# Start-up reordering on TensorE and VectorE, a fifth PSUM bank for the gate/up ring, and related moves of value-buffer clearing, score scaling and weight loads

A Trainium2 kernel in raw Bass, reviewed for correctness before it was run.

## The reference

~~~python
import numpy as np
import jax
import jax.numpy as jnp
def _softmax(x, axis=-1):
    return jax.nn.softmax(x, axis=axis)
def _gelu(x):
    return jax.nn.gelu(x, approximate=True)
def _silu(x):
    return jax.nn.silu(x)
def _sigmoid(x):
    return jax.nn.sigmoid(x)
def _layernorm(x, axis=-1, eps=1e-05):
    m = jnp.mean(x, axis=axis, keepdims=True)
    v = jnp.var(x, axis=axis, keepdims=True)
    return (x - m) / jnp.sqrt(v + eps)
def _scatter_add(tgt, idx, src, axis=0):
    return tgt.at[idx].add(src)
def _segment_sum(src, seg, n):
    return jax.ops.segment_sum(src, seg, n)
kernel_name = 'mk_adaln_d1_jaxref_r8_5775f3'
def setup_inputs(seed: int=0):
    np.random.seed(seed)
    _w = jnp.asarray
    def _L0_attn_setup():
        import jax, jax.numpy as jnp
        import numpy as np
        DT = 1.0
        N_HEAD = 16
        key = jax.random.key(seed)
        ks = jax.random.split(key, 10)
        B, T, D = (2, 256, 128)
        s = 1.0 / np.sqrt(D)
        return {'x': jax.random.normal(ks[0], (B, T, D), dtype=jnp.float32), 'Wq': jax.random.uniform(ks[1], (D, D), jnp.float32, -s, s), 'bq': jnp.zeros((D,), jnp.float32), 'Wk': jax.random.uniform(ks[2], (D, D), jnp.float32, -s, s), 'bk': jnp.zeros((D,), jnp.float32), 'Wv': jax.random.uniform(ks[3], (D, D), jnp.float32, -s, s), 'bv': jnp.zeros((D,), jnp.float32), 'Wo': jax.random.uniform(ks[4], (D, D), jnp.float32, -s, s), 'bo': jnp.zeros((D,), jnp.float32), 'alpha': jnp.float32(0.01)}
    _L0_attn_in = _L0_attn_setup()
    def _L0_ffn_setup():
        import jax, jax.numpy as jnp
        import numpy as np
        B, S, D = (2, 256, 128)
        E, K, F = (16, 2, 64)
        FS = 128
        key = jax.random.key(seed)
        ks = jax.random.split(key, 8)
        def w(k, shape, fan_in):
            return jax.random.normal(k, shape, jnp.float32) / np.sqrt(fan_in).astype(np.float32)
        return {'x': jax.random.normal(ks[0], (B, S, D), jnp.float32), 'Wr': w(ks[1], (D, E), D), 'Wg': w(ks[2], (E, D, F), D), 'Wu': w(ks[3], (E, D, F), D), 'Wd': w(ks[4], (E, F, D), F), 'Sg': w(ks[5], (D, FS), D), 'Su': w(ks[6], (D, FS), D), 'Sd': w(ks[7], (FS, D), FS)}
    _L0_ffn_in = _L0_ffn_setup()
    _L0_c = _w((lambda *s: np.random.randn(*s).astype(np.float32) * 0.05)(8, 128))
    _L0_wmod = _w((lambda *s: np.random.randn(*s).astype(np.float32) * 0.05)(128, 6 * 128) * 128 ** (-0.5))
    _d = {'L0_attn_x': _L0_attn_in['x'], 'L0_attn_Wq': _L0_attn_in['Wq'], 'L0_attn_bq': _L0_attn_in['bq'], 'L0_attn_Wk': _L0_attn_in['Wk'], 'L0_attn_bk': _L0_attn_in['bk'], 'L0_attn_Wv': _L0_attn_in['Wv'], 'L0_attn_bv': _L0_attn_in['bv'], 'L0_attn_Wo': _L0_attn_in['Wo'], 'L0_attn_bo': _L0_attn_in['bo'], 'L0_attn_alpha': _L0_attn_in['alpha'], 'L0_ffn_Wr': _L0_ffn_in['Wr'], 'L0_ffn_Wg': _L0_ffn_in['Wg'], 'L0_ffn_Wu': _L0_ffn_in['Wu'], 'L0_ffn_Wd': _L0_ffn_in['Wd'], 'L0_ffn_Sg': _L0_ffn_in['Sg'], 'L0_ffn_Su': _L0_ffn_in['Su'], 'L0_ffn_Sd': _L0_ffn_in['Sd'], 'L0_c': _L0_c, 'L0_wmod': _L0_wmod}
    _x0 = _d['L0_attn_x']
    _d['L0_attn_x'] = jax.random.normal(jax.random.fold_in(jax.random.key(seed), 1), (8, 256, 128), dtype=_x0.dtype)
    del _x0
    return _d
def reference(L0_attn_x, L0_attn_Wq, L0_attn_bq, L0_attn_Wk, L0_attn_bk, L0_attn_Wv, L0_attn_bv, L0_attn_Wo, L0_attn_bo, L0_attn_alpha, L0_ffn_Wr, L0_ffn_Wg, L0_ffn_Wu, L0_ffn_Wd, L0_ffn_Sg, L0_ffn_Su, L0_ffn_Sd, L0_c, L0_wmod):
    def _L0_attn_ref(x, Wq, bq, Wk, bk, Wv, bv, Wo, bo, alpha):
        import jax, jax.numpy as jnp
        import numpy as np
        DT = 1.0
        N_HEAD = 16
        B, T, D = x.shape
        H = N_HEAD
        hd = D // H
        scale = hd ** (-0.5)
        q = (x @ Wq.T + bq).reshape(B, T, H, hd)
        k = (x @ Wk.T + bk).reshape(B, T, H, hd)
        v = (x @ Wv.T + bv).reshape(B, T, H, hd)
        scores = jnp.einsum('bqhd,bkhd->bhqk', q, k) * scale
        idx = jnp.arange(T)
        lag = jnp.abs(idx[:, None] - idx[None, :]).astype(jnp.float32)
        decay = jnp.exp(-alpha * lag * DT)
        scores = scores * decay
        attn = jax.nn.softmax(scores, axis=-1)
        out = jnp.einsum('bhqk,bkhd->bqhd', attn, v).reshape(B, T, D)
        return out @ Wo.T + bo
    def _L0_ffn_ref(x, Wr, Wg, Wu, Wd, Sg, Su, Sd):
        import jax, jax.numpy as jnp
        import numpy as np
        B, S, D = (2, 256, 128)
        E, K, F = (16, 2, 64)
        FS = 128
        b, s, d = x.shape
        T = b * s
        xf = x.reshape(T, d)
        shared = jax.nn.silu(xf @ Sg) * (xf @ Su) @ Sd
        probs = jax.nn.softmax(xf @ Wr, axis=-1)
        topk_p, topk_i = jax.lax.top_k(probs, K)
        n_exp = Wr.shape[1]
        cw = jnp.zeros((T, n_exp), x.dtype).at[jnp.arange(T)[:, None], topk_i].add(topk_p)
        def step(acc, ew):
            wg, wu, wd, c = ew
            y = jax.nn.silu(xf @ wg) * (xf @ wu) @ wd
            return (acc + y * c[:, None], None)
        routed, _ = jax.lax.scan(step, jnp.zeros_like(xf), (Wg, Wu, Wd, cw.T))
        return (routed + shared).reshape(b, s, d)
    x = L0_attn_x
    mod = (_silu(L0_c) @ L0_wmod).reshape(L0_c.shape[0], 6, 1, -1)
    sa, ca, ga, sb, cb, gb = (mod[:, 0], mod[:, 1], mod[:, 2], mod[:, 3], mod[:, 4], mod[:, 5])
    ga = (2 * (ga >= 0) - 1) * jnp.maximum(jnp.abs(ga), 0.25)
    gb = (2 * (gb >= 0) - 1) * jnp.maximum(jnp.abs(gb), 0.25)
    h = _layernorm(x, axis=-1) * (1 + ca) + sa
    x = x + ga * _L0_attn_ref(h, L0_attn_Wq, L0_attn_bq, L0_attn_Wk, L0_attn_bk, L0_attn_Wv, L0_attn_bv, L0_attn_Wo, L0_attn_bo, L0_attn_alpha)
    h = _layernorm(x, axis=-1) * (1 + cb) + sb
    x = x + gb * _L0_ffn_ref(h, L0_ffn_Wr, L0_ffn_Wg, L0_ffn_Wu, L0_ffn_Wd, L0_ffn_Sg, L0_ffn_Su, L0_ffn_Sd)
    return x
_drawn_inputs = setup_inputs
def setup_inputs(seed=0):
    import zlib
    import numpy as np
    out = dict(_drawn_inputs(seed))
    spreads = {'L0_attn_bq': (0.0, 0.8),
     'L0_attn_bk': (0.0, 0.8),
     'L0_attn_bv': (0.0, 0.564),
     'L0_attn_bo': (0.0, 0.313)}
    factors = {'L0_attn_Wq': 8.0,
     'L0_attn_Wk': 8.0,
     'L0_attn_Wv': 8.0,
     'L0_attn_Wo': 3.802,
     'L0_ffn_Wr': 3.323,
     'L0_ffn_Wg': 3.324,
     'L0_ffn_Wu': 3.144,
     'L0_ffn_Wd': 3.139}
    for name, (base, spread) in spreads.items():
        noise = np.random.default_rng([zlib.crc32(name.encode()), seed]).standard_normal(out[name].shape)
        drawn = base * np.exp(spread * noise) if base else spread * noise
        out[name] = jnp.asarray(drawn.astype(out[name].dtype))
    for name, factor in factors.items():
        out[name] = (out[name] * factor).astype(out[name].dtype)
    return out
~~~

## The kernel before

This version passed the check below.

Parts that the change does not touch are left out, as marked.

~~~python
from contextlib import ExitStack
import numpy as np
import concourse.bass as bass
from concourse import mybir
F32 = mybir.dt.float32
F32R = mybir.dt.float32r
BF16 = mybir.dt.bfloat16
ALU = mybir.AluOpType
ACT = mybir.ActivationFunctionType
AX_X = mybir.AxisListType.X
P = 128
NB, SEQ, D = 8, 256, 128
HEADS, HD = 16, 8
E, FE, FS = 16, 64, 128
EPS = 1e-5
CHUNK = 512
NCHUNK = NB * SEQ // CHUNK
TT = CHUNK // P
BPC = CHUNK // SEQ
QUAD = 4
NG = HEADS // QUAD
STEPS = BPC * HEADS
QUADS = STEPS // QUAD
SLOTS = 4
VW, VD = 32, 9
NU = E * FE // P + FS // P
ROUTED = NU - 1
STACK = SLOTS * 16
PAIR = QUAD // 2
RING = 2 * QUAD
SB = QUAD
FR = 5
GU = 4
LAG_D = 5
NEG = -3.0e38
HUGE = 3.0e38
Q_HI, Q_LO, K_LO, K_HI = range(4)
SLOT_BLOCKS = ((Q_HI, K_HI), (Q_HI, K_LO), (Q_LO, K_HI), (Q_LO, K_LO))
SPLITS = ((0, 4), (0, 5), (0, 6), (1, 0), (1, 2), (1, 4), (2, 0), (2, 2), (2, 6))
W_Q, W_K, W_V, W_O = range(4)
B_Q, B_K, B_V, B_O = range(4)
SA, CA1, SB_, CB1, GA, GB = range(6)
GA_IN, SB_IN, CB_IN, GB_IN = range(2, 6)
def build(nc, x, x_t, c_t, w_first, v_first, w_attn, vecs, alpha, w_r, w_gu, w_d, w_mod, lag, ident, out):
    x_v = x.rearrange("(n p) d -> p n d", p=P)
    cw_dram = nc.dram_tensor("cw_dram", [NCHUNK, E, CHUNK], F32)
    with ExitStack() as ctx:
        def sb(name, shape, dt=F32):
            return ctx.enter_context(nc.sbuf_tensor(name, shape, dt))
        def sem(name):
            return ctx.enter_context(nc.semaphore(name))
# ... lines 52 to 96 left out
        struck = sb("struck", [P, TT, E + 8])
        ex, rz, zs = sb("ex", [P, TT, E]), sb("rz", [P, TT]), sb("zs", [P, TT])
        cw = sb("cw", [P, TT, E])
        cw_t = sb("cw_t", [E, CHUNK])
        cwb = sb("cwb", [P, ROUTED, CHUNK])
        act_hi = sb("act_hi", [P, FR, CHUNK], F32R)
        act_lo = sb("act_lo", [P, FR, CHUNK], F32R)
        bank = [ctx.enter_context(nc.psum_tensor(f"bank{i}", [P, CHUNK], F32)) for i in range(8)]
        ps_s, ps_t, ps_o, ps_m = bank[0:SB], bank[SB:SB + 2], bank[6], bank[7]
        ps_first = (*ps_t, ps_m, ps_o)
        ps_gu, ps_y = bank[0:GU], bank[GU:GU + 2]
        s = {n: sem(n) for n in (
            "ld_x0 ld_x0b ld_ct ld_id ld_vf ld_x xb_ok ld_mod ld_mod_b ld_first ld_attn ld_decay ld_ffn nalpha_ok decay_raw decay_ok silu_ok modt_mm modt_ok modb_mm modb_ok "
            "stats_a mv_a vare_a rstd_a xn_a lnt_a h_a warm_ok first_mm first_hi first_ok bo_mm bo_ok gate_a gate_b gate_c gate_ok gabo_ok vone_ok pool_init lg_init whi_ok wlo_ok "
            "stats_ok mv_ok vare_ok rstd_ok nmean_ok nmr_ok xn_ok lnt_done h_ok qk_mm qk_hi_ok qk_lo_ok v_mm v_ok "
            "s_done ttr_done nd_done t_done exp_done pv_done ot_ok c_done rs_ok norm_ok "
            "at_done at_ok wo_done rt_ok rx_done x2_ok stats2_ok mv2_ok vare2_ok rstd2_ok nmean2_ok nmr2_ok xn2_ok ln2t_done "
            "h2t_ok h2hi_ok h2lo_ok r_done lg_ok top_ok fill_ok ls_ok struck_ok ex_ok zs_ok rz_ok em_ok "
            "cw_ok cwt_done cwt_ok cw_out "
            "gate_done up_done silu_done mul_done act_ok ahi_ok alo_ok down_done "
            "y_added alo_last").split()}
        s_st = [sem(f"stacked{g}") for g in range(NG)]
# ... lines 119 to 139 left out
        def _(sp):
# ... lines 141 to 173 left out
                    sp.dma_start(cwb[k * FE:k * FE + FE, u, :],
                                 cw_dram[c, e:e + 1, :].to_broadcast([FE, CHUNK])).then_inc(s_cwb[u], 16)
            def out_of(c):
                cols = slice(c * CHUNK, c * CHUNK + CHUNK)
                sp.dma_start(out[:, cols], xt[:, cols]).then_inc(s_out, 16)
            for c in range(NCHUNK):
                for g in range(NG):
                    if c or g:
                        stack(c, g)
                    if c == 0 and g == 1:
                        for ap, dram in ((wr_sb[:], w_r), (wgu_sb[:], w_gu), (wd_sb[:], w_d)):
                            load(ap, dram, "ld_ffn")
                for k in {1: (0,), 2: (1,), NCHUNK - 1: (2, 3)}.get(c, ()):
                    sp.wait_ge(s["wlo_ok"], 2 * k + 2)
                    cols = slice(k * CHUNK, k * CHUNK + CHUNK)
                    sp.dma_start(xt[:, cols], x_t[:, cols]).then_inc(s_xt[k], 16)
            weights_out(0)
            sp.wait_ge(s["cw_out"], 16)
            for u in range(ROUTED):
# ... lines 193 to 211 left out
        def _(pool):
            nc.gpsimd.memset(nhalf[:], -0.5).then_inc(s["pool_init"], 1)
            nc.gpsimd.memset(lg[:], NEG).then_inc(s["lg_init"], 1)
            def rstd_of(c, mv_, var_, rstd_, nmean_, ready, mid, done, neg, shifted):
                pool.wait_ge(s[ready], c + 1)
                nc.gpsimd.tensor_scalar(var_[:], mv_[:, :, 1], 1.0, EPS, ALU.mult, ALU.add).then_inc(s[mid], 1)
                if c:
                    pool.wait_ge(s[shifted], c)
                nc.gpsimd.tensor_scalar(nmean_[:], mv_[:, :, 0], -1.0, None, ALU.mult).then_inc(s[neg], 1)
                pool.wait_ge(s[mid], c + 1)
                nc.gpsimd.tensor_tensor(rstd_[:], var_[:], nhalf[:], ALU.pow).then_inc(s[done], 1)
            def shift_of(c, nmean_, rstd_, nmr_, ready, mid, done):
                pool.wait_ge(s[ready], c + 1)
                pool.wait_ge(s[mid], c + 1)
                nc.gpsimd.tensor_tensor(nmr_[:], nmean_[:], rstd_[:], ALU.mult).then_inc(s[done], 1)
            def ln1(c):
                rstd_of(c, mv, var_e, rstd, nmean, "mv_ok", "vare_ok", "rstd_ok", "nmean_ok", "nmr_ok")
# ... lines 229 to 236 left out
            def negdiff(i, q):
                for n in range(QUAD * q, QUAD * q + QUAD):
                    if i == 0 and n == QUAD + 2:
                        ln1(1)
                    pool.wait_ge(s["ttr_done"], i * STEPS + n + 1)
                    for t in range(BPC):
                        last = nc.gpsimd.tensor_scalar(sc[:, n % RING, t, :], sc[:, n % RING, t, :], -1.0,
                                                       mx[:, n % RING, t:t + 1], ALU.mult, ALU.add)
                    last.then_inc(s["nd_done"], 1)
            def biased(c):
                pool.wait_ge(s_xt[c], 16)
                pool.wait_ge(s["gabo_ok"], 1)
                for b in range(BPC):
                    at = c * BPC + b
                    last = nc.gpsimd.tensor_scalar(seq_of(c, b), seq_of(c, b), 1.0, ga_bo[:, at:at + 1], ALU.mult, ALU.add)
                last.then_inc(s["xb_ok"], 1)
            def chunk(i):
                for q in range(QUADS):
# ... lines 255 to 257 left out
                    if q == 0 and 0 < i < NCHUNK - 1:
                        ln1(i + 1)
                    if q == (4 if i == NCHUNK - 1 else 6) and i:
                        ln2(i - 1)
            def root_first(tiles_, ready, mid, done):
                pool.wait_ge(s[ready], 1)
                nc.gpsimd.tensor_scalar(var_e[:, tiles_], mv[:, tiles_, 1], 1.0, EPS, ALU.mult, ALU.add).then_inc(s[mid], 1)
                pool.wait_ge(s[mid], 1)
                nc.gpsimd.tensor_tensor(rstd[:, tiles_], var_e[:, tiles_], nhalf[:, tiles_], ALU.pow).then_inc(s[done], 1)
            nc.gpsimd.memset(v_one[:, 0, :], 0.0).then_inc(s["pool_init"], 1)
            pool.wait_ge(s["pool_init"], 2)
            cells = v_one[:, 0, 0:TT * HEADS * VW].rearrange("p (a w) -> p a w", w=VW)
            nc.gpsimd.memset(cells[:, :, VD + HD:VD + HD + 1], 1.0).then_inc(s["vone_ok"], 1)
            root_first(slice(0, BPC), "mv_a", "vare_a", "rstd_a")
            root_first(slice(BPC, TT), "mv_ok", "vare_ok", "rstd_ok")
            nc.gpsimd.tensor_scalar(nmean[:], mv[:, :, 0], -1.0, None, ALU.mult).then_inc(s["nmean_ok"], 1)
            shift_of(0, nmean, rstd, nmr, "rstd_ok", "nmean_ok", "nmr_ok")
            for i in range(NCHUNK):
                chunk(i)
            for i in range(NCHUNK):
                for u in range(NU if i < NCHUNK - 1 else NU - 1):
                    pool.wait_ge(s["ahi_ok"], i * NU + u + 1)
                    nc.gpsimd.tensor_tensor(act_lo[:, (i * NU + u) % FR, :], act[:, (i * NU + u) % FR, :],
                                            act_hi[:, (i * NU + u) % FR, :].bitcast(F32), ALU.subtract).then_inc(s["alo_ok"], 1)
                    if i == 0 and u == 0:
                        biased(NCHUNK - 1)
                    if i == 0 and u == 7:
# ... lines 285 to 287 left out
        def _(act_e):
# ... lines 289 to 304 left out
            def qk_hi_of(c, i, ps):
                act_e.wait_ge(s["qk_mm"], c * 2 + i + 1)
                if c and i == 0:
                    act_e.wait_ge(s_st[NG - 1], c * STACK)
                nc.scalar.activation(qk[:, (Q_HI, K_HI)[i], :], ps[:], ACT.Identity,
                                     bias=vec_sb[:, (B_Q, B_K)[i]:(B_Q, B_K)[i] + 1],
                                     scale=1.0).then_inc(s["qk_hi_ok"], 1)
            def v_take(c, ps):
# ... lines 313 to 316 left out
                nc.scalar.activation(cells[:, :, VD:VD + HD], ps[:].rearrange("p (a d) -> p a d", d=HD),
                                     ACT.Copy).then_inc(s["v_ok"], 1)
            def out_t(c, k):
                act_e.wait_ge(s["pv_done"], c * QUADS + 4 * k + 4)
                if 2 * c + k >= 2:
                    act_e.wait_ge(s["c_done"], 2 * c + k - 1)
                nc.scalar.activation(o_t[:, k, :], ps_o[:], ACT.Copy).then_inc(s["ot_ok"], 1)
            def exps(i, q, half):
                for n in range(QUAD * q + PAIR * half, QUAD * q + PAIR * half + PAIR):
                    act_e.wait_ge(s["t_done"], i * STEPS + n + 1)
                    if n % QUAD == 0 and (i or n >= RING):
                        act_e.wait_ge(s["pv_done"], i * QUADS + n // QUAD - 1)
                    nc.scalar.activation(pr[:, n % RING, :, :].rearrange("p a b -> p (a b)"), turn_bank(i, n)[:],
                                         ACT.Exp, scale=-1.0).then_inc(s["exp_done"], 1)
            def attn_take(c):
                act_e.wait_ge(s["at_done"], c + 1)
                nc.scalar.activation(attn_t[:], ps_m[:], ACT.Copy).then_inc(s["at_ok"], 1)
            def x2_take(c):
                act_e.wait_ge(s["rx_done"], c + 1)
                nc.scalar.activation(xs_of(c), ps_m[:].rearrange("p (t d) -> p t d", t=TT), ACT.Copy).then_inc(s["x2_ok"], 1)
            def h2(c):
                act_e.wait_ge(s["ln2t_done"], c + 1)
# ... lines 339 to 344 left out
            def h2_upper(c):
                act_e.wait_ge(s["h2t_ok"], c + 1)
                nc.scalar.activation(of_chunk(h2_hi, c), h2_t[:], ACT.Copy).then_inc(s["h2hi_ok"], 1)
            def r_take(c):
                act_e.wait_ge(s["r_done"], c + 1)
                if c:
                    act_e.wait_ge(s["struck_ok"], c)
                nc.scalar.activation(lg[:, :, 0:E], ps_m[:, 0:TT * E].rearrange("p (t e) -> p t e", t=TT),
                                     ACT.Copy).then_inc(s["lg_ok"], 1)
            def router_exp(c):
                act_e.wait_ge(s["ls_ok"], c + 1)
                nc.scalar.activation(ex[:], ex[:], ACT.Exp).then_inc(s["ex_ok"], 1)
            def weights_take(c):
                act_e.wait_ge(s["cwt_done"], c + 1)
                if c:
                    act_e.wait_ge(s["cw_out"], 16 * c)
                nc.scalar.activation(cw_t[:], ps_m[0:E, :], ACT.Copy).then_inc(s["cwt_ok"], 1)
            def split(k):
                if k == 0:
                    act_e.wait_ge(s["ld_ffn"], 48)
                nc.scalar.activation(wgu_hi[:, k, :, :], wgu_sb[:, k, :, :], ACT.Copy)
                nc.scalar.activation(wd_hi[:, k, :], wd_sb[:, k, :], ACT.Copy).then_inc(s["whi_ok"], 1)
            def early(i, q):
                last = i == NCHUNK - 1
# ... lines 369 to 398 left out
            def chunk(i):
                prev, nxt = i > 0, i < NCHUNK - 1
                for q in range(QUADS):
# ... lines 402 to 421 left out
                    if (i, q) in SPLITS:
                        split(SPLITS.index((i, q)))
            act_e.dma_start(vf_sb[:], v_first).then_inc(s["ld_vf"], 16)
            act_e.dma_start(alpha_sb[:], alpha.to_broadcast([P, 1])).then_inc(s["ld_decay"], 16)
            act_e.dma_start(vec_sb[:], vecs).then_inc(s["ld_attn"], 16)
            act_e.wait_ge(s["ld_ct"], 16)
            nc.scalar.activation(silu_c[:], ct_sb[:], ACT.Silu).then_inc(s["silu_ok"], 1)
            act_e.wait_ge(s["pool_init"], 1)
            nc.scalar.activation(spare[:], nhalf[:], ACT.Exp)
            act_e.wait_ge(s["vone_ok"], 1)
            nc.scalar.activation(v_one[:, 1, :], v_one[:, 0, :], ACT.Copy).then_inc(s["vone_ok"], 1)
            def h_first(b, ready, done):
                act_e.wait_ge(s[ready], 1)
                affine(h_t[:, seq_cols(b)], ps_first[2 + b][:, 0:SEQ], b, mod_t[:, CA1, :],
                       mod_t[:, SA, :]).then_inc(s[done], 1)
            def first_hi(b):
                for k in range(2):
                    act_e.wait_ge(s["first_mm"], 2 * b + k + 1)
                    nc.scalar.activation(act_hi[:, k, seq_cols(b)], ps_first[2 * b + k][:, 0:SEQ], ACT.Identity,
                                         bias=vf_sb[:, k, 2:3], scale=vf_sb[:, k, 1:2]).then_inc(s["first_hi"], 1)
            act_e.wait_ge(s["modt_ok"], 2)
            h_first(0, "lnt_a", "h_a")
            act_e.wait_ge(s["ld_decay"], 32)
            act_e.wait_ge(s["nalpha_ok"], 1)
            nc.scalar.activation(decay[:], decay[:], ACT.Exp, scale=nalpha[:, 0:1]).then_inc(s["decay_raw"], 1)
            act_e.wait_ge(s["ld_vf"], 16)
            first_hi(0)
            h_first(1, "lnt_done", "h_ok")
            first_hi(1)
            qk_hi_of(0, 0, ps_t[0])
            qk_hi_of(0, 1, ps_t[1])
            act_e.wait_ge(s["vone_ok"], 2)
            v_take(0, ps_m)
            for i in range(NCHUNK):
# ... lines 456 to 460 left out
            def upper(i, u):
                act_e.wait_ge(s["act_ok"], i * NU + u + 1)
                if i * NU + u >= FR:
                    act_e.wait_ge(s["down_done"], i * NU + u + 1 - FR)
                nc.scalar.activation(act_hi[:, (i * NU + u) % FR, :], act[:, (i * NU + u) % FR, :], ACT.Copy).then_inc(s["ahi_ok"], 1)
            c = NCHUNK - 1
            for i in range(NCHUNK):
                for u in range(NU):
# ... lines 469 to 471 left out
                    if u < ROUTED:
                        nc.scalar.activation(gate[:], gate[:], ACT.Silu).then_inc(s["silu_done"], 1)
                    else:
                        if n > 1:
                            act_e.wait_ge(s["act_ok"], n - 1)
                        nc.scalar.activation(gate_u[:, n % 2, :], gate[:], ACT.Silu).then_inc(s["silu_done"], 1)
                    if u:
                        upper(i, u - 1)
# ... lines 480 to 506 left out
        def _(dve):
# ... lines 508 to 522 left out
            def norm(c, k):
                heads = ps_m[:].rearrange("p (a w) -> p a w", w=VW)[:, :, 0:2 * VD].rearrange(
                    "p a (l w) -> p a l w", l=2)
                dve.wait_ge(s["c_done"], 2 * c + k + 1)
                nc.vector.reciprocal(rsum[:], heads[:, :, :, HD]).then_inc(s["rs_ok"], 1)
                dve.wait_ge(s["rs_ok"], 2 * c + k + 1)
                if c and k == 0:
                    dve.wait_ge(s["at_done"], c)
                nc.vector.tensor_tensor(attn[:, :, 2 * k:2 * k + 2, :], heads[:, :, :, 0:HD],
                                        rsum[:].unsqueeze(3).to_broadcast([P, TT * QUAD, 2, HD]),
                                        ALU.mult).then_inc(s["norm_ok"], 1)
            def scaled_onto_x(c, b, ps, gate):
                at = c * BPC + b
                return nc.vector.scalar_tensor_tensor(seq_of(c, b), ps[:, seq_cols(b)], mod_t[:, gate, at:at + 1],
                                                      seq_of(c, b), ALU.mult, ALU.add)
            def residual(c):
                dve.wait_ge(s["wo_done"], c + 1)
                dve.wait_ge(s["xb_ok"], c + 1)
                for b in range(BPC):
                    last = scaled_onto_x(c, b, ps_m, GA)
# ... lines 543 to 556 left out
            def r_fill(c):
                dve.wait_ge(s["top_ok"], c + 1)
                nc.vector.memset(top8[:, :, 2:8], NEG).then_inc(s["fill_ok"], 1)
            def r_strike(c):
                dve.wait_ge(s["fill_ok"], c + 1)
# ... lines 562 to 564 left out
            def r_sum(c):
                dve.wait_ge(s["ex_ok"], c + 1)
                nc.vector.tensor_reduce(zs[:], ex[:], AX_X, ALU.add).then_inc(s["zs_ok"], 1)
            def r_inverse(c):
                dve.wait_ge(s["zs_ok"], c + 1)
                nc.vector.reciprocal(rz[:], zs[:]).then_inc(s["rz_ok"], 1)
            def r_keep(c):
                dve.wait_ge(s["struck_ok"], c + 1)
                nc.vector.scalar_tensor_tensor(cw[:], struck[:, :, 0:E], HUGE, ex[:], ALU.is_ge,
                                               ALU.mult).then_inc(s["em_ok"], 1)
            def r_weight(c):
                dve.wait_ge(s["em_ok"], c + 1)
                dve.wait_ge(s["rz_ok"], c + 1)
                nc.vector.tensor_tensor(cw[:], cw[:], rz[:].unsqueeze(2).to_broadcast([P, TT, E]),
                                        ALU.mult).then_inc(s["cw_ok"], 1)
            def head(i, n):
                dve.wait_ge(s["s_done"], i * STEPS + n + 1)
                if i or n >= RING:
                    dve.wait_ge(s["t_done"], i * STEPS + n - RING + 1)
                for t in range(BPC):
                    last = nc.vector.tensor_tensor_reduce(
                        sc[:, n % RING, t, :], ps_s[n % SB][:, t * SEQ:t * SEQ + SEQ], decay[:, t, :],
                        1.0, NEG, ALU.mult, ALU.max, mx[:, n % RING, t:t + 1])
                last.then_inc(s["ttr_done"], 1)
            def route_a(c):
                r_top(c)
            def route_b(c):
                r_shift(c)
                r_fill(c)
                r_strike(c)
            def route_c(c):
                r_sum(c)
# ... lines 597 to 612 left out
            def late(i, q):
                prev, nxt = i > 0, i < NCHUNK - 1
                if q == 0 and nxt:
                    if not prev:
                        dve.wait_ge(s["ld_x"], 16)
                    ln_stats(i + 1, stats, "stats_ok")
                    ln_mean(i + 1, stats, mv, "stats_ok", "mv_ok")
# ... lines 620 to 639 left out
            def chunk(i):
                for q in range(3 if i == 0 else 0, QUADS):
# ... lines 642 to 646 left out
                    if (i, q - 1) in SPLITS:
                        split(SPLITS.index((i, q - 1)))
            nc.vector.memset(attn_t[:], 0.0).then_inc(s["warm_ok"], 1)
            def stats_first(tiles_, loaded, st_done, done):
                dve.wait_ge(s[loaded], 16)
                for t in tiles_:
# ... lines 653 to 657 left out
                last.then_inc(s[done], 1)
            def xn_first(tiles_, ready, done):
                dve.wait_ge(s[ready], 1)
                for t in tiles_:
                    last = nc.vector.tensor_scalar(xn[:, t, :], x_all[:, t, :], mv[:, t, 0:1], rstd[:, t:t + 1],
                                                   ALU.subtract, ALU.mult)
                last.then_inc(s[done], 1)
            def first_lo(b, k):
                dve.wait_ge(s["first_hi"], 2 * b + k + 1)
                nc.vector.scalar_tensor_tensor(qk_st[:, k, 0, seq_cols(b)], ps_first[2 * b + k][:, 0:SEQ], vf_sb[:, k, 0:1],
                                               act_hi[:, k, seq_cols(b)].bitcast(F32), ALU.add,
                                               ALU.subtract).then_inc(s["first_ok"], 1)
            stats_first(range(0, BPC), "ld_x0", "stats_a", "mv_a")
            stats_first(range(BPC, TT), "ld_x0b", "stats_ok", "mv_ok")
            xn_first(range(0, BPC), "rstd_a", "xn_a")
            dve.wait_ge(s["modt_mm"], 1)
            nc.vector.tensor_copy(mod_t[:, SA, :], ps_s[0][:, 0:NB]).then_inc(s["modt_ok"], 1)
            nc.vector.tensor_scalar(mod_t[:, CA1, :], ps_s[0][:, NB:2 * NB], 1.0, None, ALU.add).then_inc(s["modt_ok"], 1)
            xn_first(range(BPC, TT), "rstd_ok", "xn_ok")
            dve.wait_ge(s["ld_decay"], 32)
            nc.vector.tensor_scalar(nalpha[:], alpha_sb[:], -1.0, None, ALU.mult).then_inc(s["nalpha_ok"], 1)
            first_lo(0, 0)
            first_lo(0, 1)
            dve.wait_ge(s["decay_raw"], 1)
            nc.vector.tensor_scalar(decay[:], decay[:], float(HD) ** -0.5, None, ALU.mult).then_inc(s["decay_ok"], 1)
            dve.wait_ge(s["modb_mm"], 1)
            nc.vector.tensor_copy(mod_t[:, SB_, :], ps_m[:, 0:NB]).then_inc(s["modb_ok"], 1)
            nc.vector.tensor_scalar(mod_t[:, CB1, :], ps_m[:, NB:2 * NB], 1.0, None, ALU.add).then_inc(s["modb_ok"], 1)
            gate = mod_t[:, GA:GB + 1, :]
            nc.vector.tensor_copy(gate, ps_m[:, 2 * NB:4 * NB].rearrange("p (m b) -> p m b", m=2)).then_inc(s["gate_a"], 1)
            dve.wait_ge(s["lg_init"], 1)
            dve.wait_ge(s["decay_ok"], 1)
            head(0, 0)
            head(0, 1)
            first_lo(1, 0)
            first_lo(1, 1)
            head(0, 2)
            qk_lo_of(0, 0, ps_t[0])
            head(0, 3)
            qk_lo_of(0, 1, ps_t[1])
            dve.wait_ge(s["bo_mm"], 1)
            nc.vector.tensor_tensor(bo2[:], ps_o[:, 0:1], vec_sb[:, B_O:B_O + 1], ALU.add).then_inc(s["bo_ok"], 1)
            head(0, 4)
            head(0, 5)
            dve.wait_ge(s["nmr_ok"], 1)
            late(0, 0)
            head(0, 6)
            head(0, 7)
            dve.wait_ge(s["gate_a"], 1)
            nc.vector.tensor_scalar(gate_s[:], gate, 0.0, 2.0, ALU.is_ge, ALU.mult).then_inc(s["gate_b"], 1)
            dve.wait_ge(s["gate_b"], 1)
            nc.vector.tensor_scalar(gate_s[:], gate_s[:], -1.0, None, ALU.add).then_inc(s["gate_b"], 1)
            dve.wait_ge(s["gate_b"], 2)
            nc.vector.tensor_tensor(gate_m[:], gate, gate_s[:], ALU.mult).then_inc(s["gate_c"], 1)
            for n in range(2 * QUAD, 3 * QUAD):
                head(0, n)
            dve.wait_ge(s["gate_c"], 1)
            nc.vector.scalar_tensor_tensor(gate, gate_m[:], 0.25, gate_s[:], ALU.max, ALU.mult).then_inc(s["gate_ok"], 1)
            dve.wait_ge(s["bo_ok"], 1)
            dve.wait_ge(s["gate_ok"], 1)
            nc.vector.tensor_scalar(ga_bo[:], mod_t[:, GA, :], bo2[:, 0:1], None, ALU.mult).then_inc(s["gabo_ok"], 1)
            for i in range(NCHUNK):
                chunk(i)
# ... lines 721 to 726 left out
            for i in range(NCHUNK):
                for u in range(NU):
# ... lines 729 to 731 left out
                    if u < ROUTED:
                        dve.wait_ge(s_cwb[u], 32 * (i + 1))
                        nc.vector.tensor_tensor(gate_u[:, n % 2, :], up[:], cwb[:, u, :],
                                                ALU.mult).then_inc(s["mul_done"], 1)
                        dve.wait_ge(s["mul_done"], i * ROUTED + u + 1)
                    dve.wait_ge(s["silu_done"], n + 1)
                    if n >= FR:
                        dve.wait_ge(s["alo_ok"], n + 1 - FR)
                    nc.vector.tensor_tensor(act[:, r, :], gate_u[:, n % 2, :], (gate if u < ROUTED else up)[:],
                                            ALU.mult).then_inc(s["act_ok"], 1)
                    if i and u == LAG_D - 1:
                        y_add(i - 1)
# ... lines 744 to 768 left out
            for b in range(BPC):
                scaled_onto_x(c, b, ps_y[c % 2], GB).then_inc(s["y_added"], 1)
        @block.tensor
        def _(pe):
            def mm(o, l, r, start=True, stop=True, check=True, transpose=False):
                return nc.tensor.matmul(o, l, r, start=start, stop=stop, skip_group_check=not check,
                                        is_transpose=transpose or None)
# ... lines 776 to 781 left out
            def lnt(c):
                pe.wait_ge(s["xn_ok"], c + 1)
                transpose4(ps_m, xn).then_inc(s["lnt_done"], 1)
            def project(c, i, ps):
                pe.wait_ge(s["h_ok"], c + 1)
                mm(ps[:], wa_sb[:, (W_Q, W_K)[i], :], h_t[:]).then_inc(s["qk_mm"], 1)
            def project_v(c, ps):
                pe.wait_ge(s["h_ok"], c + 1)
                for t in range(TT):
                    last = mm(ps[:, t * P:t * P + P], h_t[:, t * P:t * P + P], wa_sb[:, W_V, :])
                last.then_inc(s["v_mm"], 1)
            def scores(i, q):
                g, b = q // BPC, q % BPC
                if i == 0 and g == 0:
# ... lines 796 to 798 left out
                if i or q:
                    pe.wait_ge(s["ttr_done"], i * STEPS + QUAD * q)
                for t in range(BPC):
                    for j in range(QUAD):
# ... lines 803 to 807 left out
            def turn(i, q, half):
                for n in range(QUAD * q + PAIR * half, QUAD * q + PAIR * half + PAIR):
# ... lines 810 to 812 left out
                    for kt in range(BPC):
                        for qt in range(BPC):
                            at = kt * SEQ + qt * P
                            last = mm(turn_bank(i, n)[:, at:at + P], sc[:, n % RING, qt, kt * P:kt * P + P], id_f[:],
                                      transpose=True)
                    last.then_inc(s["t_done"], 1)
            def values(i, q):
                g, b = q // BPC, q % BPC
                pe.wait_ge(s["exp_done"], i * STEPS + QUAD * q + QUAD)
                if q == 0:
                    pe.wait_ge(s["v_ok"], i + 1)
                    pe.wait_ge(s["bo_ok"], 1)
                if q % 4 == 0 and (i or q):
                    pe.wait_ge(s["ot_ok"], 2 * i + q // 4)
                for kt in range(BPC):
                    for j in range(QUAD):
                        cell = (((b * BPC + kt) * NG + g) * QUAD + j) * VW + VD * (1 - g % 2)
                        last = mm(ps_o[VW * j:VW * j + VW, b * SEQ:b * SEQ + SEQ],
                                  v_one[:, i % 2, cell:cell + VW], pr[:, (QUAD * q + j) % RING, kt, :],
                                  start=q % 4 == 0 and kt == 0, stop=q % 4 == 3 and kt == BPC - 1, check=False)
                last.then_inc(s["pv_done"], 1)
            def by_token(c, k):
                pe.wait_ge(s["ot_ok"], 2 * c + k + 1)
                transpose4(ps_m, o_t[:, k, :].rearrange("p (t k) -> p t k", t=TT)).then_inc(s["c_done"], 1)
            def attn_turn(c):
                pe.wait_ge(s["norm_ok"], 2 * c + 2)
                transpose4(ps_m, attn[:].rearrange("p (t j) g d -> p t (j g d)", t=TT)).then_inc(s["at_done"], 1)
            def project_o(c):
                pe.wait_ge(s["at_ok"], c + 1)
                mm(ps_m[:], wa_sb[:, W_O, :], attn_t[:]).then_inc(s["wo_done"], 1)
            def res_turn(c):
                pe.wait_ge(s["rt_ok"], c + 1)
# ... lines 845 to 858 left out
            def early(i, q):
# ... lines 860 to 879 left out
                if q == 7 and nxt:
                    pe.wait_ge(s["v_ok"], i + 2)
                    by_token(i, 0)
            def middle(i, q):
# ... lines 884 to 932 left out
                    pe.wait_ge(s["norm_ok"], 2 * i + 1)
                    weights_turn(i - 2)
            def chunk(i):
                for q in range(QUADS):
                    if i or q:
                        scores(i, q)
                    early(i, q)
                    if q:
                        if i == 0 and q == 1:
                            pe.wait_ge(s["qk_lo_ok"], 2)
                        turn(i, q - 1, 0)
                    elif i:
                        turn(i - 1, QUADS - 1, 0)
                    middle(i, q)
                    if q > 1:
                        values(i, q - 2)
                    elif i:
                        values(i - 1, QUADS - 2 + q)
                    late(i, q)
                    if q:
                        turn(i, q - 1, 1)
                    elif i:
                        turn(i - 1, QUADS - 1, 1)
                    if i == 0 and q == 1:
                        pe.wait_ge(s["bo_ok"], 1)
                        for k in range(2):
                            mm(ps_o[:], attn_t[:, 0:P], attn_t[:])
            pe.wait_ge(s["warm_ok"], 1)
            for k in range(8):
                mm(ps_o[:, 0:P], attn_t[:, 0:P], attn_t[:, 0:P])
            pe.wait_ge(s["ld_mod"], 16)
            pe.wait_ge(s["silu_ok"], 1)
            for k, m in enumerate((SA, CA1)):
                last = mm(ps_s[0][:, k * NB:k * NB + NB], wmod_sb[:, m, :], silu_c[:])
            last.then_inc(s["modt_mm"], 1)
            def lnt_first(b, ready, done):
                pe.wait_ge(s[ready], 1)
                for t in range(BPC * b, BPC * b + BPC):
                    last = mm(ps_first[2 + b][:, t % BPC * P:t % BPC * P + P], xn[:, t, :], id_f[:], transpose=True)
                last.then_inc(s[done], 1)
            def first(b, k):
                mm(ps_first[2 * b + k][:, 0:SEQ], wf_sb[:, k, :], h_t[:, seq_cols(b)]).then_inc(s["first_mm"], 1)
            mm(ps_o[:, 0:P], attn_t[:, 0:P], attn_t[:, 0:P])
            pe.wait_ge(s["ld_id"], 16)
            lnt_first(0, "xn_a", "lnt_a")
            pe.wait_ge(s["ld_first"], 16)
            pe.wait_ge(s["h_a"], 1)
            first(0, 0)
            first(0, 1)
            lnt_first(1, "xn_ok", "lnt_done")
            pe.wait_ge(s["ld_mod_b"], 16)
            for k, m in enumerate((SB_IN, CB_IN, GA_IN, GB_IN)):
                last = mm(ps_m[:, k * NB:k * NB + NB], wmod_sb[:, m, :], silu_c[:])
            last.then_inc(s["modb_mm"], 1)
            pe.wait_ge(s["modt_ok"], 2)
            scores(0, 0)
            pe.wait_ge(s["h_ok"], 1)
            pe.wait_ge(s["gate_a"], 1)
            first(1, 0)
            first(1, 1)
            pe.wait_ge(s["ld_attn"], 32)
            project(0, 0, ps_t[0])
            project(0, 1, ps_t[1])
            pe.wait_ge(s["first_ok"], 4)
            mm(ps_o[:, 0:1], wa_sb[:, W_O, :], vec_sb[:, B_V:B_V + 1]).then_inc(s["bo_mm"], 1)
            project_v(0, ps_m)
            for i in range(NCHUNK):
                chunk(i)
            turn(NCHUNK - 1, QUADS - 1, 0)
            values(NCHUNK - 1, QUADS - 2)
            turn(NCHUNK - 1, QUADS - 1, 1)
            pe.wait_ge(s["wlo_ok"], NU)
            def part(i, u, half, done):
                dst, hi, lo = ps_gu[(2 * (i * NU + u) + half) % GU], of_chunk(h2_hi, i), of_chunk(h2_lo, i)
                mm(dst[:], wgu_hi[:, u, half, :], hi, stop=False)
                mm(dst[:], wgu_lo[:, u, half, :], hi, start=False, stop=False)
                mm(dst[:], wgu_hi[:, u, half, :], lo, start=False).then_inc(s[done], 1)
            def down(i, u):
                end = i * NU + u == NCHUNK * NU - 1
# ... lines 1012 to 1017 left out
                if end:
                    pe.wait_ge(s["alo_last"], 1)
                mm(ps_y[i % 2][:], wd_hi[:, u, :], lo, start=False, stop=u == NU - 1, check=False).then_inc(s["down_done"], 1)
            c = NCHUNK - 1
            for i in range(NCHUNK):
                if i:
                    pe.wait_ge(s["h2lo_ok"], i + 1)
                for u in range(NU):
                    n = i * NU + u
                    if n > 1:
                        pe.wait_ge(s["act_ok"], n - 1)
                    if u >= LAG_D:
                        down(i, u - LAG_D)
                    elif i:
                        down(i - 1, u - LAG_D + NU)
                    part(i, u, 0, "gate_done")
                    part(i, u, 1, "up_done")
                    if n == 0:
                        values(c, QUADS - 1)
                    if i == 0:
                        if u == 1:
                            pe.wait_ge(s["lg_ok"], c)
                            by_token(c, 1)
                        if u == 3:
                            attn_turn(c)
                        if u == 4:
# ... lines 1044 to 1060 left out
_OUT = ("out_0_dram", (D, NB * SEQ))
def kernel(**inputs):
# ... lines 1063 to 1093 left out
    args = [nc.dram_tensor(k, v.shape, mybir.dt.from_np(v.dtype), kind="ExternalInput").ap()
            for k, v in arrays.items()]
    args.append(nc.dram_tensor(_OUT[0], _OUT[1], F32, kind="ExternalOutput").ap())
# ... lines 1097 to 1100 left out
~~~

## The change

The change shortens the start of the kernel and loosens the expert phase. Attention scores begin sooner: the second half of the first layernorm and the remaining modulation products move behind the first score quad, the value projection moves behind the second, and short warm-up matmuls fill the TensorE gaps. The second value buffer is cleared on GpSimd instead of being copied on ScalarE, and the 1/sqrt(head) factor moves from a pass over `decay` into the score reduction. In the expert phase the attention output bank joins the gate/up ring, so a gate product may start one unit earlier, and the expert weight load and splits are respaced.

~~~diff
--- before.py
+++ after.py
@@ -29,15 +29,15 @@
 PAIR = QUAD // 2
 RING = 2 * QUAD
 SB = QUAD
 FR = 5
-GU = 4
+GU = 5
 LAG_D = 5
 NEG = -3.0e38
 HUGE = 3.0e38
 Q_HI, Q_LO, K_LO, K_HI = range(4)
 SLOT_BLOCKS = ((Q_HI, K_HI), (Q_HI, K_LO), (Q_LO, K_HI), (Q_LO, K_LO))
-SPLITS = ((0, 4), (0, 5), (0, 6), (1, 0), (1, 2), (1, 4), (2, 0), (2, 2), (2, 6))
+SPLITS = ((0, 5), (0, 6), (1, 0), (1, 2), (1, 4), (2, 0), (2, 2), (2, 4), (2, 6))
 W_Q, W_K, W_V, W_O = range(4)
 B_Q, B_K, B_V, B_O = range(4)
 SA, CA1, SB_, CB1, GA, GB = range(6)
 GA_IN, SB_IN, CB_IN, GB_IN = range(2, 6)
@@ -102,12 +102,12 @@
         act_hi = sb("act_hi", [P, FR, CHUNK], F32R)
         act_lo = sb("act_lo", [P, FR, CHUNK], F32R)
         bank = [ctx.enter_context(nc.psum_tensor(f"bank{i}", [P, CHUNK], F32)) for i in range(8)]
         ps_s, ps_t, ps_o, ps_m = bank[0:SB], bank[SB:SB + 2], bank[6], bank[7]
-        ps_first = (*ps_t, ps_m, ps_o)
-        ps_gu, ps_y = bank[0:GU], bank[GU:GU + 2]
+        ps_first, ps_mod = (*ps_t, ps_m, ps_o), ps_o[:, P:2 * P]
+        ps_gu, ps_y = (*bank[0:SB], bank[6]), bank[SB:SB + 2]
         s = {n: sem(n) for n in (
-            "ld_x0 ld_x0b ld_ct ld_id ld_vf ld_x xb_ok ld_mod ld_mod_b ld_first ld_attn ld_decay ld_ffn nalpha_ok decay_raw decay_ok silu_ok modt_mm modt_ok modb_mm modb_ok "
+            "ld_x0 ld_x0b ld_ct ld_id ld_vf ld_x xb_ok ld_mod ld_mod_b ld_first ld_attn ld_decay ld_ffn nalpha_ok decay_raw silu_ok modt_mm modt_ok modb_mm modb_ok "
             "stats_a mv_a vare_a rstd_a xn_a lnt_a h_a warm_ok first_mm first_hi first_ok bo_mm bo_ok gate_a gate_b gate_c gate_ok gabo_ok vone_ok pool_init lg_init whi_ok wlo_ok "
             "stats_ok mv_ok vare_ok rstd_ok nmean_ok nmr_ok xn_ok lnt_done h_ok qk_mm qk_hi_ok qk_lo_ok v_mm v_ok "
             "s_done ttr_done nd_done t_done exp_done pv_done ot_ok c_done rs_ok norm_ok "
             "at_done at_ok wo_done rt_ok rx_done x2_ok stats2_ok mv2_ok vare2_ok rstd2_ok nmean2_ok nmr2_ok xn2_ok ln2t_done "
@@ -179,9 +179,9 @@
             for c in range(NCHUNK):
                 for g in range(NG):
                     if c or g:
                         stack(c, g)
-                    if c == 0 and g == 1:
+                    if c == 0 and g == NG - 1:
                         for ap, dram in ((wr_sb[:], w_r), (wgu_sb[:], w_gu), (wd_sb[:], w_d)):
                             load(ap, dram, "ld_ffn")
                 for k in {1: (0,), 2: (1,), NCHUNK - 1: (2, 3)}.get(c, ()):
                     sp.wait_ge(s["wlo_ok"], 2 * k + 2)
@@ -263,16 +263,20 @@
                 pool.wait_ge(s[ready], 1)
                 nc.gpsimd.tensor_scalar(var_e[:, tiles_], mv[:, tiles_, 1], 1.0, EPS, ALU.mult, ALU.add).then_inc(s[mid], 1)
                 pool.wait_ge(s[mid], 1)
                 nc.gpsimd.tensor_tensor(rstd[:, tiles_], var_e[:, tiles_], nhalf[:, tiles_], ALU.pow).then_inc(s[done], 1)
-            nc.gpsimd.memset(v_one[:, 0, :], 0.0).then_inc(s["pool_init"], 1)
-            pool.wait_ge(s["pool_init"], 2)
-            cells = v_one[:, 0, 0:TT * HEADS * VW].rearrange("p (a w) -> p a w", w=VW)
-            nc.gpsimd.memset(cells[:, :, VD + HD:VD + HD + 1], 1.0).then_inc(s["vone_ok"], 1)
+            def clear_values(k):
+                nc.gpsimd.memset(v_one[:, k, :], 0.0).then_inc(s["pool_init"], 1)
+                pool.wait_ge(s["pool_init"], 2 + k)
+                cells = v_one[:, k, 0:TT * HEADS * VW].rearrange("p (a w) -> p a w", w=VW)
+                nc.gpsimd.memset(cells[:, :, VD + HD:VD + HD + 1], 1.0).then_inc(s["vone_ok"], 1)
+            clear_values(0)
             root_first(slice(0, BPC), "mv_a", "vare_a", "rstd_a")
             root_first(slice(BPC, TT), "mv_ok", "vare_ok", "rstd_ok")
             nc.gpsimd.tensor_scalar(nmean[:], mv[:, :, 0], -1.0, None, ALU.mult).then_inc(s["nmean_ok"], 1)
             shift_of(0, nmean, rstd, nmr, "rstd_ok", "nmean_ok", "nmr_ok")
+            pool.wait_ge(s["xn_ok"], 1)
+            clear_values(1)
             for i in range(NCHUNK):
                 chunk(i)
             for i in range(NCHUNK):
                 for u in range(NU if i < NCHUNK - 1 else NU - 1):
@@ -427,10 +431,8 @@
             act_e.wait_ge(s["ld_ct"], 16)
             nc.scalar.activation(silu_c[:], ct_sb[:], ACT.Silu).then_inc(s["silu_ok"], 1)
             act_e.wait_ge(s["pool_init"], 1)
             nc.scalar.activation(spare[:], nhalf[:], ACT.Exp)
-            act_e.wait_ge(s["vone_ok"], 1)
-            nc.scalar.activation(v_one[:, 1, :], v_one[:, 0, :], ACT.Copy).then_inc(s["vone_ok"], 1)
             def h_first(b, ready, done):
                 act_e.wait_ge(s[ready], 1)
                 affine(h_t[:, seq_cols(b)], ps_first[2 + b][:, 0:SEQ], b, mod_t[:, CA1, :],
                        mod_t[:, SA, :]).then_inc(s[done], 1)
@@ -583,9 +585,9 @@
                     dve.wait_ge(s["t_done"], i * STEPS + n - RING + 1)
                 for t in range(BPC):
                     last = nc.vector.tensor_tensor_reduce(
                         sc[:, n % RING, t, :], ps_s[n % SB][:, t * SEQ:t * SEQ + SEQ], decay[:, t, :],
-                        1.0, NEG, ALU.mult, ALU.max, mx[:, n % RING, t:t + 1])
+                        float(HD) ** -0.5, NEG, ALU.mult, ALU.max, mx[:, n % RING, t:t + 1])
                 last.then_inc(s["ttr_done"], 1)
             def route_a(c):
                 r_top(c)
             def route_b(c):
@@ -667,43 +669,39 @@
                 nc.vector.scalar_tensor_tensor(qk_st[:, k, 0, seq_cols(b)], ps_first[2 * b + k][:, 0:SEQ], vf_sb[:, k, 0:1],
                                                act_hi[:, k, seq_cols(b)].bitcast(F32), ALU.add,
                                                ALU.subtract).then_inc(s["first_ok"], 1)
             stats_first(range(0, BPC), "ld_x0", "stats_a", "mv_a")
-            stats_first(range(BPC, TT), "ld_x0b", "stats_ok", "mv_ok")
             xn_first(range(0, BPC), "rstd_a", "xn_a")
             dve.wait_ge(s["modt_mm"], 1)
             nc.vector.tensor_copy(mod_t[:, SA, :], ps_s[0][:, 0:NB]).then_inc(s["modt_ok"], 1)
             nc.vector.tensor_scalar(mod_t[:, CA1, :], ps_s[0][:, NB:2 * NB], 1.0, None, ALU.add).then_inc(s["modt_ok"], 1)
-            xn_first(range(BPC, TT), "rstd_ok", "xn_ok")
             dve.wait_ge(s["ld_decay"], 32)
             nc.vector.tensor_scalar(nalpha[:], alpha_sb[:], -1.0, None, ALU.mult).then_inc(s["nalpha_ok"], 1)
+            stats_first(range(BPC, TT), "ld_x0b", "stats_ok", "mv_ok")
             first_lo(0, 0)
             first_lo(0, 1)
+            xn_first(range(BPC, TT), "rstd_ok", "xn_ok")
+            dve.wait_ge(s["lg_init"], 1)
             dve.wait_ge(s["decay_raw"], 1)
-            nc.vector.tensor_scalar(decay[:], decay[:], float(HD) ** -0.5, None, ALU.mult).then_inc(s["decay_ok"], 1)
-            dve.wait_ge(s["modb_mm"], 1)
-            nc.vector.tensor_copy(mod_t[:, SB_, :], ps_m[:, 0:NB]).then_inc(s["modb_ok"], 1)
-            nc.vector.tensor_scalar(mod_t[:, CB1, :], ps_m[:, NB:2 * NB], 1.0, None, ALU.add).then_inc(s["modb_ok"], 1)
-            gate = mod_t[:, GA:GB + 1, :]
-            nc.vector.tensor_copy(gate, ps_m[:, 2 * NB:4 * NB].rearrange("p (m b) -> p m b", m=2)).then_inc(s["gate_a"], 1)
-            dve.wait_ge(s["lg_init"], 1)
-            dve.wait_ge(s["decay_ok"], 1)
             head(0, 0)
             head(0, 1)
+            head(0, 2)
             first_lo(1, 0)
             first_lo(1, 1)
-            head(0, 2)
+            head(0, 3)
             qk_lo_of(0, 0, ps_t[0])
-            head(0, 3)
             qk_lo_of(0, 1, ps_t[1])
             dve.wait_ge(s["bo_mm"], 1)
+            dve.wait_ge(s["modb_mm"], 1)
             nc.vector.tensor_tensor(bo2[:], ps_o[:, 0:1], vec_sb[:, B_O:B_O + 1], ALU.add).then_inc(s["bo_ok"], 1)
-            head(0, 4)
-            head(0, 5)
+            nc.vector.tensor_copy(mod_t[:, SB_, :], ps_mod[:, 0:NB]).then_inc(s["modb_ok"], 1)
+            nc.vector.tensor_scalar(mod_t[:, CB1, :], ps_mod[:, NB:2 * NB], 1.0, None, ALU.add).then_inc(s["modb_ok"], 1)
+            gate = mod_t[:, GA:GB + 1, :]
+            nc.vector.tensor_copy(gate, ps_mod[:, 2 * NB:4 * NB].rearrange("p (m b) -> p m b", m=2)).then_inc(s["gate_a"], 1)
+            for n in range(QUAD, 2 * QUAD):
+                head(0, n)
             dve.wait_ge(s["nmr_ok"], 1)
             late(0, 0)
-            head(0, 6)
-            head(0, 7)
             dve.wait_ge(s["gate_a"], 1)
             nc.vector.tensor_scalar(gate_s[:], gate, 0.0, 2.0, ALU.is_ge, ALU.mult).then_inc(s["gate_b"], 1)
             dve.wait_ge(s["gate_b"], 1)
             nc.vector.tensor_scalar(gate_s[:], gate_s[:], -1.0, None, ALU.add).then_inc(s["gate_b"], 1)
@@ -820,9 +818,9 @@
                 g, b = q // BPC, q % BPC
                 pe.wait_ge(s["exp_done"], i * STEPS + QUAD * q + QUAD)
                 if q == 0:
                     pe.wait_ge(s["v_ok"], i + 1)
-                    pe.wait_ge(s["bo_ok"], 1)
+                    pe.wait_ge(s["gate_a"], 1)
                 if q % 4 == 0 and (i or q):
                     pe.wait_ge(s["ot_ok"], 2 * i + q // 4)
                 for kt in range(BPC):
                     for j in range(QUAD):
@@ -938,8 +936,10 @@
                         scores(i, q)
                     early(i, q)
                     if q:
                         if i == 0 and q == 1:
+                            modulate_rest()
+                            project_v(0, ps_m)
                             pe.wait_ge(s["qk_lo_ok"], 2)
                         turn(i, q - 1, 0)
                     elif i:
                         turn(i - 1, QUADS - 1, 0)
@@ -953,14 +953,21 @@
                         turn(i, q - 1, 1)
                     elif i:
                         turn(i - 1, QUADS - 1, 1)
                     if i == 0 and q == 1:
-                        pe.wait_ge(s["bo_ok"], 1)
+                        pe.wait_ge(s["v_ok"], 1)
                         for k in range(2):
-                            mm(ps_o[:], attn_t[:, 0:P], attn_t[:])
+                            mm(ps_m[:, 0:P], attn_t[:, 0:P], attn_t[:, 0:P])
+            def modulate_rest():
+                pe.wait_ge(s["ld_mod_b"], 16)
+                for k, m in enumerate((SB_IN, CB_IN, GA_IN, GB_IN)):
+                    last = mm(ps_mod[:, k * NB:k * NB + NB], wmod_sb[:, m, :], silu_c[:])
+                last.then_inc(s["modb_mm"], 1)
+            def warm(n):
+                for k in range(n):
+                    mm(ps_o[:, 0:P], attn_t[:, 0:P], attn_t[:, 0:P])
             pe.wait_ge(s["warm_ok"], 1)
-            for k in range(8):
-                mm(ps_o[:, 0:P], attn_t[:, 0:P], attn_t[:, 0:P])
+            warm(8)
             pe.wait_ge(s["ld_mod"], 16)
             pe.wait_ge(s["silu_ok"], 1)
             for k, m in enumerate((SA, CA1)):
                 last = mm(ps_s[0][:, k * NB:k * NB + NB], wmod_sb[:, m, :], silu_c[:])
@@ -971,32 +978,28 @@
                     last = mm(ps_first[2 + b][:, t % BPC * P:t % BPC * P + P], xn[:, t, :], id_f[:], transpose=True)
                 last.then_inc(s[done], 1)
             def first(b, k):
                 mm(ps_first[2 * b + k][:, 0:SEQ], wf_sb[:, k, :], h_t[:, seq_cols(b)]).then_inc(s["first_mm"], 1)
-            mm(ps_o[:, 0:P], attn_t[:, 0:P], attn_t[:, 0:P])
+            warm(2)
             pe.wait_ge(s["ld_id"], 16)
             lnt_first(0, "xn_a", "lnt_a")
+            warm(3)
             pe.wait_ge(s["ld_first"], 16)
             pe.wait_ge(s["h_a"], 1)
             first(0, 0)
             first(0, 1)
+            pe.wait_ge(s["modt_ok"], 2)
+            warm(4)
+            scores(0, 0)
             lnt_first(1, "xn_ok", "lnt_done")
-            pe.wait_ge(s["ld_mod_b"], 16)
-            for k, m in enumerate((SB_IN, CB_IN, GA_IN, GB_IN)):
-                last = mm(ps_m[:, k * NB:k * NB + NB], wmod_sb[:, m, :], silu_c[:])
-            last.then_inc(s["modb_mm"], 1)
-            pe.wait_ge(s["modt_ok"], 2)
-            scores(0, 0)
             pe.wait_ge(s["h_ok"], 1)
-            pe.wait_ge(s["gate_a"], 1)
             first(1, 0)
             first(1, 1)
             pe.wait_ge(s["ld_attn"], 32)
             project(0, 0, ps_t[0])
             project(0, 1, ps_t[1])
             pe.wait_ge(s["first_ok"], 4)
             mm(ps_o[:, 0:1], wa_sb[:, W_O, :], vec_sb[:, B_V:B_V + 1]).then_inc(s["bo_mm"], 1)
-            project_v(0, ps_m)
             for i in range(NCHUNK):
                 chunk(i)
             turn(NCHUNK - 1, QUADS - 1, 0)
             values(NCHUNK - 1, QUADS - 2)
@@ -1023,15 +1026,19 @@
                 if i:
                     pe.wait_ge(s["h2lo_ok"], i + 1)
                 for u in range(NU):
                     n = i * NU + u
-                    if n > 1:
-                        pe.wait_ge(s["act_ok"], n - 1)
                     if u >= LAG_D:
                         down(i, u - LAG_D)
                     elif i:
                         down(i - 1, u - LAG_D + NU)
+                    if n == 2:
+                        pe.wait_ge(s["ot_ok"], 2 * NCHUNK)
+                    elif n > 2:
+                        pe.wait_ge(s["act_ok"], n - 2)
                     part(i, u, 0, "gate_done")
+                    if n > 1:
+                        pe.wait_ge(s["act_ok"], n - 1)
                     part(i, u, 1, "up_done")
                     if n == 0:
                         values(c, QUADS - 1)
                     if i == 0:
~~~

## The check

The check is the build for the chip, then a run in the instruction-level simulator with its race detector on. The run must end, and the outputs must be finite and agree with the reference within bounds. The ways it can end:

A. it passes
B. a data race: two accesses to the same memory (SBUF, PSUM or DRAM) that nothing orders, a PSUM bank conflict among them
C. a semaphore race: a wait that different increments can meet, or an increment or clear that is not ordered with a wait and can change what the wait sees
D. deadlock or hang: instructions wait on each other for ever, whether the build finds the cycle, the simulator stops, or the run times out
E. NaN or inf turns up in an output or on the way
F. wrong values: finite, but they differ from the reference by more than the check allows
G. a read of memory that was never written or still holds another tile's data, or an access out of bounds
H. the build refuses the kernel: no space, an operand or instruction that the hardware rules do not allow, or a check of the builder such as low-precision accumulation
I. the chip stops the program with an error

## The review, before the run

**Gate/up ring, GU = 5.** Product m = 2n+half uses ring slot m % 5, so its predecessor is m-5.
- Gate n replaces up n-3. `pe.wait_ge(s["act_ok"], n - 2)` means units through n-3 are finished.
- Up n replaces gate n-2. `act_ok >= n - 1` covers it.
- First uses: n=0 takes banks 0 and 1, n=1 takes 2 and 3, and n=2 takes bank 6 and then bank 0. Bank 6 is `ps_o`. Its last reader is the eighth `out_t`, and `ot_ok >= 2 * NCHUNK` is 8. Bank 0 at n=2 waits for `act_ok` 1.
- `ps_y` stays on banks 4 and 5, and `ps_m` is bank 7, so neither overlaps the ring.
- `down` now precedes the `act_ok` waits. It consumes unit n-5 and needs the hi/lo copies, not this wait.
- The consumers' bank selection is in lines left out. It must use `% GU` as `part` does.

**Bank 6 at the start.** The sequence is warm-ups, `lnt_first(1)`, the ACT read `h_first(1)`, `h_ok`, `first(1,1)`, the reads by `first_hi` and `first_lo`, `first_ok` 4, the `bo_mm` product, then `modulate_rest` in columns 128–159.
- VectorE waits for both `bo_mm` and `modb_mm` before reading column 0, so no read meets a TensorE write in that bank.
- A later start flag clears written-bits, not data, as the Trainium skill's PSUM page states. The bias column therefore survives.
- `values(0,0)` waits for `gate_a`, the last of the VectorE reads. The old code likewise used `gate_a` to cover the two modulation reads before it.

**Bank 7.** `first(1,0)` follows `h_ok`, and `h_first(0)` has already read the bank by then. `project_v(0, ps_m)` follows `first_ok` 4. The new dummy matmuls into `ps_m` follow `v_ok` 1.

**Bank 0 and `ps_t`.** `modt_ok` 2 precedes `scores(0, 0)`. `project` follows that score quad, whose operands come from `first_lo(0, ·)`. `qk_lo_ok` 2 still precedes `turn`.

**Deadlock at start-up.**
- VectorE blocks on `modb_mm` after head 3 and both `qk_lo_of` calls. TensorE reaches `modulate_rest` after `scores(0,1)`, which needs `ttr_done` 4, and heads 0–3 are already done.
- Heads 4–7 need only `scores(0,1)`, issued earlier. `scores(0,2)` needs `ttr_done` 8, which follows `gate_a`.
- GpSimd stops before `negdiff` n=6 for `mv_ok` 2. Heads 6 and 7 do not need GpSimd, so `late(0,0)` still runs.
- `xn_ok` depends on `first_lo(0,1)` and `rstd_ok`, neither of which needs `clear_values(1)`.

**Value buffers.** `pool_init` reaches 1, 2, 3 on one engine, and the waits 2+k match. `vone_ok` reaches 2 only after both buffers hold their ones. ScalarE still waits for 2 before `v_take(0)`, and TensorE follows through `v_ok`.

**Layernorm order.** `late(0,0)` overwrites `mv` after `nmr_ok`, so GpSimd's reads are finished. `stats_first` for tiles 2–3 touches other columns than `xn_first` for tiles 0–1.

**Splits and loads.** There are still nine splits, none at q=7, so VectorE's q-1 lookup finds each one. The xt reloads need `wlo_ok` 2, 4, 6 and 8, which complete in chunks 0, 1, 2 and 2, before the SP waits placed at chunks 1, 2, 3 and 3. `ld_ffn` still totals 48.

**Scaling.** `decay_raw` now orders the ACT write of `decay` before head 0. The factor 8^-0.5 takes the slot that held 1.0. If it reached `sc` but not `mx`, the exponentials could underflow, since unscaled row maxima may be in the hundreds. If it scales the product before the max, softmax is unchanged apart from rounding.

The least trusted places are that scale operand and the unseen gate/up selection. The orderings that can be seen all close.

A 86%, B 3%, C 1%, D 3%, E 2%, F 3%, G 1%, H 1%, I 0%.

Forecast: A

## The result

The version passed the check.

## An earlier try

An earlier version of this change deadlocked:

~~~text
DeadlockException: Deadlock detected!
simulate(): machine quiescent with 42 timeline(s) still parked — deadlock:
  core 0 I-1286: parked on SemWait { wait: SyncWait { sync_type: semaphore, id: 198, ant_name: Some("gate_done"), wait_mode: sem_ge_imm, wait_value: Some(1), wait_reg: None }, receive_overhead_ns: 8 }
  core 0 I-1288: parked on DeviceAcquire { device: Engine { engine: Activation, component: WAIT_STAGE }, role: OTHER, parts: DeviceParts { mask: 65535, mode: 0 } }
  core 0 I-175: parked on SemWait { wait: SyncWait { sync_type: semaphore, id: 201, ant_name: Some("mul_done"), wait_mode: sem_ge_imm, wait_value: Some(1), wait_reg: None }, receive_overhead_ns: 0 }
  core 0 I-2260: parked on SemWait { wait: SyncWait { sync_type: semaphore, id: 199, ant_name: Some("up_done"), wait_mode: sem_ge_imm, wait_value: Some(1), wait_reg: None }, receive_overhead_ns: 11 }
  core 0 I-4165: parked on DeviceAcquire { device: Engine { engine: PE, component: WAIT_STAGE }, role: OTHER, parts: DeviceParts { mask: 65535, mode: 0 } }
[cut]
~~~

From that version to this one:

~~~diff
--- before.py
+++ after.py
@@ -30,19 +30,19 @@
 RING = 2 * QUAD
 SB = QUAD
 FR = 5
 GU = 5
 LAG_D = 5
 NEG = -3.0e38
 HUGE = 3.0e38
 Q_HI, Q_LO, K_LO, K_HI = range(4)
 SLOT_BLOCKS = ((Q_HI, K_HI), (Q_HI, K_LO), (Q_LO, K_HI), (Q_LO, K_LO))
-SPLITS = ((0, 5), (0, 6), (0, 7), (1, 0), (1, 2), (1, 4), (2, 0), (2, 2), (2, 6))
+SPLITS = ((0, 5), (0, 6), (1, 0), (1, 2), (1, 4), (2, 0), (2, 2), (2, 4), (2, 6))
 W_Q, W_K, W_V, W_O = range(4)
 B_Q, B_K, B_V, B_O = range(4)
 SA, CA1, SB_, CB1, GA, GB = range(6)
 GA_IN, SB_IN, CB_IN, GB_IN = range(2, 6)
 def build(nc, x, x_t, c_t, w_first, v_first, w_attn, vecs, alpha, w_r, w_gu, w_d, w_mod, lag, ident, out):
     x_v = x.rearrange("(n p) d -> p n d", p=P)
     cw_dram = nc.dram_tensor("cw_dram", [NCHUNK, E, CHUNK], F32)
     with ExitStack() as ctx:
         def sb(name, shape, dt=F32):
~~~

## Which parts matter

Each of these was run through the same check:

- the change without its part at lines 183 to 275 (from `if c == 0 and g == 1:`) of the kernel before: deadlocked ("DeadlockException: Deadlock detected! / simulate(): machine quiescent with 25 timeline(s) still parked — deadlock: /   core 0 I-1578: parked on SemWait { wait: SyncWait { sync_type: semaphore, id: 157, ant_name: Some("s_done"), wait_mode: sem_ge_imm, wait_value: Some(9), wait_reg: None }, receive_overhead_ns: 11 }")

## Why

The two shown failures are both counts that one engine produces and another waits for. They decide the two most fragile places.

**Split slots.** ScalarE runs a split under `if (i, q) in SPLITS`. VectorE runs its half one quad later, under `if (i, q - 1) in SPLITS`, with `q` below QUADS = 32 / 4 = 8. Its largest `q - 1` is therefore 6. The earlier try listed `(0, 7)`, and only `SPLITS` differs between that try and this version.
- ScalarE met nine entries and VectorE eight, so `wlo_ok` would end at 8.
- On TensorE, `pe.wait_ge(s["wlo_ok"], NU)`, with NU = 9, stands after the last `turn` and before the first `part`. VectorE leaves its chunk loop with no ninth increment to give.
- That is a missing increment rather than a cycle. It fits the parked waits on `gate_done` 1 and `up_done` 1, since no gate product is issued. The `wlo_ok` wait itself is not in the printed part of the list.
- The new list keeps nine entries with no `q` above 6.

**Value buffers.** ScalarE's copy into `v_one[:, 1, :]` and its `vone_ok` increment are gone; `clear_values(1)` on GpSimd replaces them. Leaving out lines 183 to 275 also restores the early weight load, but the printed number matches the missing increment.
- `vone_ok` stops at 1, and ScalarE, after `qk_hi_of`, stays at `act_e.wait_ge(s["vone_ok"], 2)` before `v_take(0, ps_m)`.
- TensorE issues `scores(0, 1)`, which brings `s_done` to 8, then stops before `scores(0, 2)`, at the latest at the end of q = 1 on `pe.wait_ge(s["v_ok"], 1)`.
- VectorE reaches head 8 and wants `s_done` 9, the printed wait.

In the full change `pool_init` runs 1, 2, 3 against waits `2 + k`. `clear_values(1)` waits for `xn_ok` after both `root_first` calls. Placed before the second, it would hold back the `rstd_ok` that `xn_ok` needs (not run).

**Start-up order on VectorE.** TensorE issues `scores(0, 1)` before `modulate_rest()`, and that quad needs `ttr_done` 4. VectorE runs heads 0 to 3 before `dve.wait_ge(s["modb_mm"], 1)`. With `head(0, 3)` after that wait, the two engines would wait on each other (not run).

**Bank 6 at the start.** The bias column is column 0 and the products in `ps_mod` fill columns 128 to 159. VectorE waits for both `bo_mm` and `modb_mm` before reading. `values` covers those columns, so its wait became `pe.wait_ge(s["gate_a"], 1)`, after the last read. `bo_ok` would name only the first of the four reads, though `scores(0, 2)`, earlier on TensorE, also waits for `ttr_done` 8, which comes after all four in VectorE's order.

**Ring of five.** Gate n reuses the slot of up n-3 and waits for `act_ok` n-2. Up n reuses the slot of gate n-2 and waits for `act_ok` n-1. Using n-2 for both would let up n overwrite a gate still in use (not run). Bank 6 joins at n = 2 behind `ot_ok` 8, which `by_token(c, 1)` already waited for at n = 1.

**Scale.** `float(HD) ** -0.5` replaces 1.0 in the score reduction, and the pass over `decay` is gone. Leaving 1.0 would make scores about 2.83 times too large (not run).

The evidence does not isolate the ring, the bank 6 layout or the scale. Consumer bank choice and the score waits stand in left-out lines. For these the pass, with the race detector on, is the only run that completed. Nothing shows whether the start became faster.

## On a chip

No chip run is shown, so the new overlaps on banks 6 and 7 rest on the semaphore lines in the code and on the simulator's race detector. The Trainium skill's "PSUM — Partial Sum Buffer" says that two engines in one bank and quadrant at once raise an error and can return wrong data, so an ordering missed there would matter. Whether the added `warm` matmuls keep the TensorE clock up is not shown by any run here.

## The review in hindsight

The forecast of A was right, and two of its checks are confirmed by the runs. "There are still nine splits, none at q=7, so VectorE's q-1 lookup finds each one" names exactly the slip that deadlocked the earlier try. "`vone_ok` reaches 2 only after both buffers hold their ones" is the count whose loss fits the deadlock when that part is left out. The review also followed `v_ok` on to TensorE.

The decisive step was to compare increments with waits across engines, rather than to look at each moved line alone. The start-up walk also noticed that heads 0 to 3 stand before the `modb_mm` wait, which is what keeps that pair of engines apart.

There is no real flaw. The split line could have named the holder, `pe.wait_ge(s["wlo_ok"], NU)`, and shown that eight increments would leave it one short. The review put least trust in the scale operand and the unseen bank selection. The pass raised no complaint about either, and the deadlocks shown came from counts.

## What to carry to other kernels

When two engines walk one schedule list with an offset between them, check every entry against both loop ranges, and compare the total of increments with the final wait. When a buffer's set-up moves from one engine to another, move its semaphore increment with it, and follow a missing count through every engine that waits downstream. A deadlock's printed wait value can then help to narrow down where the issuing engine stopped.
